# A change to a kernel

A Trainium2 kernel in raw Bass. Each change is traced through the code before it is run; then its result is given, and at the end why.

## The inputs

From the reference program:

~~~python
kernel_name = 'mk_gnn_preln_d4_gnn_r32_aa1ee0'
~~~

The reference program's inputs, by name, type and shape:

~~~text
x: float32 [625, 512]
src: int32 [10000]
dst: int32 [10000]
edge_attr_128: float32 [10000, 128]
edge_attr_4: float32 [10000, 4]
edge_attr_8: float32 [10000, 8]
edge_attr_8_n2: float32 [10000, 8]
edge_type_8: int32 [10000]
edge_weight: float32 [10000]
L0_gnn_Wqkv: float32 [512, 1536]
L0_gnn_bqkv: float32 [1536]
L0_gnn_Wo: float32 [512, 512]
L0_gnn_bo: float32 [512]
L0_gnn_ln1_g: float32 [512]
L0_gnn_ln1_b: float32 [512]
L0_gnn_W1: float32 [512, 2048]
L0_gnn_b1: float32 [2048]
L0_gnn_W2: float32 [2048, 512]
L0_gnn_b2: float32 [512]
L0_gnn_ln2_g: float32 [512]
L0_gnn_ln2_b: float32 [512]
L1_gnn_W_up0: float32 [128, 128]
L1_gnn_W_up1: float32 [128, 128]
L1_gnn_W_mlp1: float32 [8, 64]
L1_gnn_W_mlp2: float32 [64, 64]
L1_gnn_W_mlp3: float32 [64, 64]
L1_gnn_W_mlp4: float32 [64, 512]
L1_gnn_W_out0: float32 [256, 128]
L1_gnn_W_out1: float32 [256, 128]
L2_gnn_hk_W1: float32 [640, 512]
L2_gnn_hk_b1: float32 [512]
L2_gnn_hk_g: float32 [512]
L2_gnn_hk_be: float32 [512]
L2_gnn_hk_W2: float32 [512, 512]
L2_gnn_hk_b2: float32 [512]
L2_gnn_hv_W1: float32 [640, 512]
L2_gnn_hv_b1: float32 [512]
L2_gnn_hv_g: float32 [512]
L2_gnn_hv_be: float32 [512]
L2_gnn_hv_W2: float32 [512, 512]
L2_gnn_hv_b2: float32 [512]
L2_gnn_hq_W1: float32 [512, 512]
L2_gnn_hq_b1: float32 [512]
L2_gnn_hq_g: float32 [512]
L2_gnn_hq_be: float32 [512]
L2_gnn_hq_W2: float32 [512, 512]
L2_gnn_hq_b2: float32 [512]
L2_gnn_no_W1: float32 [1024, 512]
L2_gnn_no_b1: float32 [512]
L2_gnn_no_g: float32 [512]
L2_gnn_no_be: float32 [512]
L2_gnn_no_W2: float32 [512, 512]
L2_gnn_no_b2: float32 [512]
L3_gnn_W: float32 [512, 512]
L3_gnn_a_src: float32 [8, 64]
L3_gnn_a_dst: float32 [8, 64]
L3_gnn_et_emb: float32 [8, 8]
L3_gnn_ln_gamma: float32 [512]
L3_gnn_ln_beta: float32 [512]
~~~

## The kernel

This version passes the check below. Parts that the changes do not touch are left out, as marked.

~~~python
import math
from contextlib import ExitStack
import concourse.bass as bass
from concourse import mybir
F32 = mybir.dt.float32
I32 = mybir.dt.int32
BF16 = mybir.dt.bfloat16
ALU = mybir.AluOpType
ACT = mybir.ActivationFunctionType
AX = mybir.AxisListType
P = 128
NODES, D = 625, 512
NB = 5
EDGES = 10000
EP, EC = 125, 80
NT = EDGES // P + 1 + NB
# ... lines 17 to 22 stand in the diff
RW = RS + 128
F_SRC, F_DST, F_W, F_TYPE, F_A4, F_A8, F_A8N = 0, 1, 2, 3, 4, 8, 16
SEG = SLOTS // P
# ... lines 26 to 28 left out
class Env:
    pass
def hold(eng, *waits):
    waits = [(sem, value) for sem, value in waits if not (isinstance(value, int) and value <= 0)]
    for sem, value in waits:
        eng.wait_ge(sem, value)
    if waits:
        eng.nop(nofuse=True)
def turns(eng, n, body):
# ... lines 38 to 43 stand in the diff
    def __call__(self, ins):
        ins.then_inc(self.sem, 1)
        self.n += 1
    def settle(self):
        hold(self.eng, (self.sem, self.base + self.n))
# ... lines 49 to 61 left out
def ln_scalar(a, e, s, src, dst, func):
# ... lines 63 to 65 left out
    for b in range(NB):
        a.activation(dst[:, b, :], src[:, b, :], func, bias=e.nbias[:, b:b + 1],
                     scale=e.rstd[:, b:b + 1]).then_inc(s.normed, 1)
def ln_sems(e, name):
    s = Env()
    s.stats, s.aggr, s.vare, s.sd = e.sem(f"{name}_stats"), e.sem(f"{name}_aggr"), e.sem(f"{name}_vare"), e.sem(f"{name}_sd")
    s.rstd, s.norm, s.normed = e.sem(f"{name}_rstd"), e.sem(f"{name}_norm"), e.sem(f"{name}_normed")
# ... lines 73 to 77 left out
        def _(v):
            ln_vector(v, e, s, src)
        @block.scalar
        def _(a):
            ln_scalar(a, e, s, src, dst, func)
def node_linear(e, name, srcs, dstT, gb, funcT, lin, evac, ln=None):
    nc = e.nc
    s = ln_sems(e, name) if ln else None
    turned, copied = e.sem(f"{name}_turned"), e.sem(f"{name}_copied")
    summed, taken = e.sem(f"{name}_summed"), e.sem(f"{name}_taken")
# ... lines 88 to 90 left out
    R = 4
# ... lines 92 to 151 left out
    done = e.sem(f"{name}_stored")
    with e.nc.Block() as block:
        @block.sync
        def _(sp):
            for table, tile in pairs:
                sp.dma_start(table.rearrange("(b p) n -> p b n", p=P), tile).then_inc(done, 16)
            sp.wait_ge(done, 16 * len(pairs))
# ... lines 159 to 207 left out
            for tile, src in ((e.srcs, i["src"]), (e.dsts, i["dst"]), (e.kinds, i["edge_type_8"]), (e.weights, i["edge_weight"])):
# ... lines 209 to 217 left out
    fields = e.sem("fields")
    marked, used, cleared = e.sem("cnt_marked"), e.sem("cnt_used"), e.sem("cnt_cleared")
# ... lines 220 to 228 left out
            def turn(it):
                for u in range(U):
                    hold(v, (used, it * U + (u + 1)))
                    v.tensor_scalar(e.mark[:, u, :], e.nodeno[0:EP, :], e.dstf[:, bass.ds(it * U + u, 1)], None,
                                    ALU.is_equal).then_inc(marked, 1)
# ... lines 234 to 307 left out
    cols, gone = e.sem("rec_cols"), e.sem("rec_gone")
# ... lines 309 to 311 left out
            def turn(it):
                for u in range(U):
                    hold(a, (written[u], it * 16))
                    a.activation(e.recbuf[:, u, 0:RS], e.small[:, bass.ds(it * U + u, 1), :].rearrange("p a f -> p (a f)"), ACT.Copy).then_inc(staged, 1)
                    a.activation(e.recbuf[:, u, RS:RW], e.a128[:, bass.ds(it * U + u, 1), :].rearrange("p a f -> p (a f)"), ACT.Copy).then_inc(staged, 1)
# ... lines 317 to 336 left out
        def _(pe):
            pe.transpose(e.ps[0][0:NT, 0:P], e.dloc[:, :], e.ident[:, :]).then_inc(sv, 1)
# ... lines 339 to 418 left out
def segment_softmax(e, name, H, floor_zero):
    nc = e.nc
    io, sv = e.sem(f"{name}_io"), e.sem(f"{name}_steps")
    turned, ex = e.sem(f"{name}_turned"), e.sem(f"{name}_exp")
    W = H * SEG
# ... lines 424 to 430 left out
    with nc.Block() as block:
# ... lines 432 to 481 left out
        def _(a):
            a.wait_ge(ex, 1)
            a.activation(A, A, ACT.Exp).then_inc(ex, 1)
        @block.sync
        def _(sp):
            sp.dma_start(A3, e.rowd[0:H, 0:SLOTS].rearrange("h (p j) -> p h j", p=P)).then_inc(io, 16)
# ... lines 488 to 513 stand in the diff
        i = pe.transpose(ps[0:H, u * P:(u + 1) * P], lg[:, u, 0:H], e.ident[:, :])
    i.then_inc(turned, 1)
def split3(v, st, e, dst, src, width):
# ... lines 517 to 525 left out
def split_table(e, name, dst, src, width):
    with e.nc.Block() as block:
        @block.vector
        def _(v):
            split3(v, Steps(v, e.sem(f"{name}_split")), e, dst, src, width)
def at_destination(pe, e, ps, t, table, a, b):
    blk = pe.value_load(e.blki[0:1, bass.ds(t, 1)], min_val=0, max_val=NB - 1)
    for k in range(3):
        i = pe.matmul(ps, e.ohT[:, bass.ds(t * P, P)], table[:, bass.ds(blk, 1), k, a:b].rearrange("p a n -> p (a n)"),
# ... lines 535 to 576 stand in the diff
            def turn(it):
                hold(a, (turned, it + 1), (stored, it * 16))
                a.activation(e.rowb[0:H, :], e.ps[0][0:H, :], ACT.Copy).then_inc(rows, 1)
            turns(a, NI, turn)
        @block.sync
        def _(sp):
            def turn(it):
                hold(sp, (rows, it + 1))
                sp.dma_start(e.rowd[0:H, bass.ds(it * (U * P), U * P)], e.rowb[0:H, :]).then_inc(stored, 16)
            turns(sp, NI, turn)
            sp.wait_ge(stored, 16 * NI)
# ... lines 588 to 609 stand in the diff
                hold(a, (turned, it))
                a.dma_start(e.rowb[0:H, :], e.rowd2[0:H, bass.ds(it * (U * P), U * P)]).then_inc(rowin, 16)
                hold(a, (turned, it + 1))
                a.activation(e.wt[:, bass.ds(it * U, U), 0:H], e.ps[7][:, 0:U * H].rearrange("p (u h) -> p u h", u=U),
                             ACT.Copy).then_inc(wts, 1)
# ... lines 615 to 637 stand in the diff
                    i = pe.transpose(e.ps[7][:, u * H:(u + 1) * H], e.rowb[0:H, u * P:(u + 1) * P], e.ident[0:H, 0:H])
                i.then_inc(turned, 1)
            def sums(it):
                for u in range(U):
                    blk = pe.value_load(e.blki[0:1, bass.ds(it * U + u, 1)], min_val=0, max_val=NB - 1)
                    hold(pe, (oh, it * U + (u + 1)), (msg, it * U + (u + 1)))
                    pe.matmul(e.ps[6][:, bass.ds(blk * 16, H)], e.oh[:, u, :],
# ... lines 645 to 651 stand in the diff
            weights(0)
            turns(pe, NI - 1, turn)
            sums(NI - 1)
def divide_sums(e, name, H, guard, bias=None):
# ... lines 656 to 679 left out
def ffn(e):
    nc = e.nc
    M = 4 * D // P
    up, gel, down, got = e.sem("f_up"), e.sem("f_gelu"), e.sem("f_down"), e.sem("f_got")
    parts = ((0, 512), (512, NB * P))
    R = 3
# ... lines 686 to 730 left out
def l1_table(e):
    nc = e.nc
    turned, copied, summed, taken = (e.sem(f"u_{f}") for f in ("turned", "copied", "summed", "taken"))
    scale = 1.0 / math.sqrt(P) * SILU_2MOM / math.sqrt(64.0)
    with nc.Block() as block:
        @block.tensor
        def _(pe):
            for b in range(NB):
                if b >= 2:
                    pe.wait_ge(copied, b - 1)
                for c in range(4):
                    src = e.h[:, b, 0:P] if c == 0 else e.h[:, b, P:D].rearrange("p (u m) -> p m u", m=3)[:, c - 1, :]
# ... lines 743 to 753 left out
        def _(a):
            for b in range(NB):
                a.wait_ge(turned, b + 1)
                a.activation(e.hT[:, 0:4, b * P:(b + 1) * P], e.ps[b % 2].rearrange("p (c n) -> p c n", c=4),
                             ACT.Copy).then_inc(copied, 1)
        @block.vector
        def _(v):
            for b in range(NB):
                v.wait_ge(summed, b + 1)
                v.tensor_scalar(e.t0[:, b, :], e.ps[2 + b % 2][:, :], scale, None, ALU.mult).then_inc(taken, 1)
# ... lines 764 to 889 stand in the diff
        @block.vector
        def _(v):
            for b in range(NB):
                v.tensor_copy(dst[:, b, :], e.acc[:, b * D:(b + 1) * D]).then_inc(taken, 1)
            v.wait_ge(taken, NB)
def l1_out(e, first, second):
    nc = e.nc
    turned, copied, summed, taken = (e.sem(f"o_{f}") for f in ("turned", "copied", "summed", "taken"))
    scale = 1.0 / math.sqrt(2.0 * P) / 10.0
    with nc.Block() as block:
# ... lines 900 to 927 left out
        def _(v):
            for b in range(NB):
                v.wait_ge(summed, b + 1)
                ps = e.ps[2 + b % 2]
                v.scalar_tensor_tensor(out=e.x[:, b, 0:P], in0=ps[:, 0:P], scalar=scale, in1=e.x[:, b, 0:P],
                                       op0=ALU.mult, op1=ALU.add).then_inc(taken, 1)
                xv = e.x[:, b, P:D].rearrange("p (n m) -> p m n", m=3)
                v.scalar_tensor_tensor(out=xv, in0=ps[:, P:D].rearrange("p (m n) -> p m n", m=3), scalar=scale, in1=xv,
                                       op0=ALU.mult, op1=ALU.add).then_inc(taken, 1)
def l2_edges(e):
# ... lines 938 to 954 stand in the diff
            self.r = off % 2
    def steps_loop(eng, head, body, tail):
        head()
        def turn(it):
            for u in range(U):
                body(T(it, u + 2), T(it, u + 1), T(it, u), T(it, u + 3))
# ... lines 961 to 963 left out
        tail(T(0, NT - 1), T(0, NT - 2))
    with nc.Block() as block:
        @block.gpsimd
# ... lines 967 to 973 stand in the diff
                for u in range(U):
                    hold(sp, (vo, it * U + (u + 1)))
                    sp.dma_start(e.vd[bass.ds((it * U + u) * P, P), :], e.vout[:, u, :]).then_inc(vst[u], 16)
                    hold(sp, (rc, it * U + (u + 1)))
                    sp.dma_start(e.rowd[0:H, bass.ds((it * U + u) * P, P)], e.rowb[0:H, u * P:(u + 1) * P]).then_inc(rst[u], 16)
# ... lines 979 to 983 left out
        def _(pe):
# ... lines 985 to 987 left out
            def first(t):
# ... lines 989 to 997 left out
            def second(t):
# ... lines 999 to 1006 left out
            def row(t):
# ... lines 1008 to 1071 left out
        def _(v):
            def norms(t):
                at = t.n * LN
# ... lines 1075 to 1096 left out
            def product(t):
                at = t.n * (PR + 1)
                hold(v, (m2k, t.n + 1), (got[1][t.u], t.turn * 16 + 16), (rt, t.turn * U))
                v.tensor_tensor(e.prod[:, :], e.ps[5][:, :], e.qg[:, t.u, 0:D], ALU.mult).then_inc(lgr, 1)
                hold(v, (lgr, at + 1))
# ... lines 1102 to 1110 stand in the diff
                product(T(0, 0))
            def body(t1, t0, tb, t2):
                norms(t1)
                product(t0)
            def tail(t0, tb):
                product(t0)
            steps_loop(v, head, body, tail)
# ... lines 1118 to 1153 stand in the diff
                hold(a, (turned, it + 1), (stored, it * 16))
                a.activation(e.rowb[0:H, :], e.ps[0][0:H, :], ACT.Copy).then_inc(rows, 1)
            turns(a, NI, turn)
        @block.sync
        def _(sp):
            def turn(it):
                hold(sp, (rows, it + 1))
                sp.dma_start(e.rowd[0:H, bass.ds(it * (U * P), U * P)], e.rowb[0:H, :]).then_inc(stored, 16)
            turns(sp, NI, turn)
            sp.wait_ge(stored, 16 * NI)
def load(e, name, pairs, later=()):
    done = e.sem(f"{name}_loaded")
# ... lines 1166 to 1173 left out
def rows(w):
# ... lines 1175 to 1181 left out
def program(nc, i, out):
    ctx = ExitStack()
    e = Env()
    e.nc = nc
    with ctx:
        uses = {}
        def sb(name, shape, dt=F32, scope=ctx):
            uses[name] = uses.get(name, 0) + 1
            t = scope.enter_context(nc.sbuf_tensor(f"{name}_{uses[name]}", shape, dt))
            return t
        sems = Env()
        sems.scope, sems.held = ctx.enter_context(ExitStack()), []
        def sem(name):
            handle = sems.scope.enter_context(nc.semaphore(name))
# ... lines 1196 to 1203 stand in the diff
        e.landed = landed
        def renew():
            with nc.Block() as block:
                @block.gpsimd
                def _(g):
                    for handle in sems.held:
                        g.sem_clear(handle)
            sems.scope.close()
            sems.held.clear()
        def table(name, n, w):
# ... lines 1214 to 1216 left out
        e.h3d = table("h3d", 64, SLOTS)
# ... lines 1218 to 1220 left out
        e.vd = table("vd", SLOTS, D)
        e.tq = table("tq", NN, D)
        e.tv = table("tv", NN, D)
        e.ts = table("ts", NN, D)
        e.th = table("th", NN, D)
        e.tkv = table("tkv", NN, 2 * D)
        e.tq2 = table("tq2", NN, D + 16)
        e.tes = table("tes", NN, 8)
        e.dlocd = table("dlocd", NT, P)
        e.psum = ctx.enter_context(nc.psum_tensor("psum", [P, 8 * 512], F32))
        e.ps = [e.psum[:, k * 512:(k + 1) * 512] for k in range(8)]
        e.acc = e.psum[:, 0:ACC]
# ... lines 1233 to 1238 left out
        e.zeros = sb("zeros", [P, 512])
        e.lane = sb("lane", [P, P])
        e.srcI = sb("srcI", [P, NT], I32)
        e.dstI = sb("dstI", [P, NT], I32)
        e.blki = sb("blki", [P, NT], I32)
        e.dloc = sb("dloc", [P, NT])
# ... lines 1245 to 1248 left out
        e.srt = sb("srt", [P, NT, RS])
# ... lines 1250 to 1255 left out
        e.vare = sb("vare", [P, NB])
        e.sd = sb("sd", [P, NB])
# ... lines 1258 to 1262 left out
        e.lg = sb("lg", [P, U, 16])
        e.oh = sb("oh", [P, U, P])
# ... lines 1265 to 1290 left out
            e.base = sb("base", [P, NB * P], F32, sc)
# ... lines 1292 to 1297 left out
            e.blk = sb("blk", [P, NT], F32, sc)
# ... lines 1299 to 1317 left out
                def _(v):
                    v.tensor_copy(e.lowerb[:, :], e.lower[:, :]).then_inc(lowb, 1)
                    v.wait_ge(lowb, 1)
# ... lines 1321 to 1336 left out
            e.tk3 = sb("tk3", [P, NB, 3, D], BF16, s1)
# ... lines 1338 to 1382 left out
        with ExitStack() as sc:
# ... lines 1384 to 1386 left out
            e.Wm1 = sb("Wm1", [8, 64], F32, sc)
            e.Wm2 = sb("Wm2", [64, 64], F32, sc)
            e.Wm3 = sb("Wm3", [64, 64], F32, sc)
            e.Wm4 = sb("Wm4", [64, 512], F32, sc)
            e.Wo0 = sb("Wo0", [P, 2, P], F32, sc)
            e.Wo1 = sb("Wo1", [P, 2, P], F32, sc)
            e.fin = sb("fin", [P, U, 8], F32, sc)
            e.fT = sb("fT", [8, 512], F32, sc)
            e.hh1 = sb("hh1", [64, 512], F32, sc)
            e.hh2 = sb("hh2", [64, 512], F32, sc)
# ... lines 1397 to 1403 stand in the diff
                           (e.Wo0[:, :, :], rows(i["L1_gnn_W_out0"])), (e.Wo1[:, :, :], rows(i["L1_gnn_W_out1"]))])
            node_ln(e, "n1", e.x, e.h, ACT.Relu)
# ... lines 1406 to 1414 stand in the diff
        with ExitStack() as sc:
            e.hvb2 = sb("hvb2", [P, D], F32, sc)
# ... lines 1417 to 1473 left out
                    e.gkv = sb("gkv", [P, U, 2 * D], F32, s3)
                    e.qg = sb("qg", [P, U, D + 16], F32, s3)
# ... lines 1476 to 1507 left out
                    def _(v):
                        for b in range(NB):
                            v.tensor_tensor(e.x[:, b, :], e.x[:, b, :], e.h[:, b, :], ALU.add).then_inc(xh, 1)
                        v.wait_ge(xh, NB)
# ... lines 1512 to 1515 left out
        with ExitStack() as sc:
# ... lines 1517 to 1523 left out
            e.tes_ = sb("tes_", [P, NB, 8], F32, sc)
            e.ted_ = sb("ted_", [P, NB, 8], F32, sc)
# ... lines 1526 to 1533 stand in the diff
                           (e.asrc[:, :], spread(i["L3_gnn_a_src"].rearrange("h d -> (h d)"))),
                           (e.adst[:, :], spread(i["L3_gnn_a_dst"].rearrange("h d -> (h d)"))),
# ... lines 1536 to 1540 left out
                def _(pe):
                    for c in range(4):
                        for r in range(4):
                            k = pe.transpose(e.ps[c][:, r * P:(r + 1) * P], e.W3[:, r, c * P:(c + 1) * P], e.ident[:, :])
                        k.then_inc(wt_, 1)
                @block.vector
                def _(v):
                    for c in range(4):
                        v.wait_ge(wt_, c + 1)
                        v.tensor_copy(e.W3T[:, c, :], e.ps[c][:, :]).then_inc(wc_, 1)
# ... lines 1551 to 1570 left out
            fin = e.sem("fin")
            with nc.Block() as block:
                @block.vector
                def _(v):
                    for b in range(NB):
                        v.tensor_tensor(e.t0[:, b, :], e.t0[:, b, :], e.h[:, b, :], ALU.add).then_inc(fin, 1)
                    v.wait_ge(fin, NB)
            node_ln(e, "n4", e.t0, e.t1, ACT.Identity)
            stored = e.sem("stored")
            with nc.Block() as block:
# ... lines 1581 to 1591 left out
                def _(sp):
                    sp.wait_ge(fin, 4 * NB)
                    sp.dma_start(out[0:(NB - 1) * P, :].rearrange("(b p) n -> p b n", p=P), e.x[:, 0:NB - 1, :]).then_inc(stored, 16)
# ... lines 1595 to 1601 stand in the diff
        e.segA = sb("segA", [P, 16 * SEG], F32, scope)
        e.segF = sb("segF", [P, 16 * SEG], F32, scope)
# ... lines 1604 to 1619 left out
~~~

## The check

Each version is built for the chip and then run in the instruction-level simulator with its race detector on. The run must end, and the outputs must be finite and agree with the reference within bounds. A version can fail by a data race, a semaphore race, a deadlock, NaN or inf, wrong values, a read of memory that it has not written, or a refusal by the build. The simulator fills memory that was never written with NaN and refuses most reads of bytes that still belong to an earlier tile.

## Change 1, to the kernel above

~~~diff
--- before.py
+++ after.py
@@ -17,6 +17,8 @@
 U = 4
 NI = NT // U
 IS = 6
+RING = 2 * IS
+RT = RING // U
 SLOTS = NT * P
 PAD_NODE = NODES
 RS = 24
@@ -38,6 +40,12 @@
     body(0)
     with eng.Fori(1, n) as it:
         body(it)
+def ring_turns(eng, body):
+    for r in range(RT):
+        body(r, r, 0)
+    with eng.Fori(1, NI // RT) as big:
+        for r in range(RT):
+            body(big * RT + r, r, big)
 class Steps:
     def __init__(self, eng, sem, base=0):
         self.eng, self.sem, self.base, self.n = eng, sem, base, 0
@@ -488,26 +496,33 @@
             sp.wait_ge(ex, 2)
             sp.dma_start(e.rowd2[0:H, 0:SLOTS].rearrange("h (p j) -> p h j", p=P), A3).then_inc(io, 16)
             sp.wait_ge(io, 32)
-def gather_loop(g, e, name, fetches, free, got, extra=None):
+def gather_loop(g, e, name, fetches, free, got, extra=None, ring=RING, K=1):
     cols = e.sem(f"{name}_cols")
-    K, S = len(fetches), IS
+    F, S = len(fetches), IS
     def turn(it):
         for half in range(2):
             first = it * (2 * S) + half * S
+            hold(g, (free, first * K - S * K))
             for k, (index, table, buf) in enumerate(fetches):
                 g.tensor_copy(e.idx[:, k, half, :], index[:, bass.ds(first, S)]).then_inc(cols, 1)
-            hold(g, (cols, it * (2 * K) + (half + 1) * K))
+            hold(g, (cols, it * (2 * F) + (half + 1) * F))
             for j in range(S):
-                u = (half * S + j) % U
-                hold(g, (free, first + (j + 1)))
+                u = (half * S + j) % ring
+                hold(g, (free, first * K + (j + 1 - ring) * K))
                 for k, (index, table, buf) in enumerate(fetches):
                     g.indirect_dma_start(buf[:, u, :], None, table[:, :],
                                          bass.IndirectOffsetOnAxis(ap=e.idx[:, k, half, j:j + 1], axis=0)).then_inc(got[k][u], 16)
                 if extra:
                     extra(g, first + j, u)
     turns(g, NT // (2 * S), turn)
-def gather_sems(e, name, n):
-    return [e.landed() for k in range(n)]
+class RingRows:
+    def __init__(self, e):
+        self.sems, self.base = e.ring_landed, e.ring_base.count
+        e.ring_base.count += 16 * (NT // RING)
+    def of_turn(self, r, big):
+        return [self.of_tile(r * U + u, big) for u in range(U)]
+    def of_tile(self, slot, big):
+        return (self.sems[slot], big * 16 + (self.base + 16))
 def row_transposes(pe, e, it, lg, H, lg_ready, ps, row_free, turned):
     hold(pe, (lg_ready, it + 1), (row_free, it))
     for u in range(U):
@@ -535,42 +550,46 @@
                       start=(k == 0), stop=(k == 2))
     return i
 def logits_l0(e):
-    H = 8
+    H, BANKS = 8, 6
     nc = e.nc
-    got = gather_sems(e, "a0", 1)
-    free, turned, rows, keys = e.sem("a0_free"), e.sem("a0_turned"), e.sem("a0_rows"), e.sem("a0_keys")
-    stored = e.sem("a0_stored")
+    got = RingRows(e)
+    turned, rows, keys, stored = e.sem("a0_turned"), e.sem("a0_rows"), e.sem("a0_keys"), e.sem("a0_stored")
     ready, summed, multiplied = e.sem("a0_ready"), e.sem("a0_summed"), e.sem("a0_multiplied")
+    def bank(r, u):
+        return e.ps[1 + (r * U + u) % BANKS]
     with nc.Block() as block:
         @block.gpsimd
         def _(g):
-            gather_loop(g, e, "a0", [(e.srcI, e.tq, e.gb0)], free, got)
-        @block.vector
-        def _(v):
-            v.sem_inc(free, U)
-            def turn(it):
+            gather_loop(g, e, "a0", [(e.srcI, e.tq, e.gb0)], multiplied, [got.sems])
+        @block.vector
+        def _(v):
+            def turn(it, r, big):
                 for u in range(U):
-                    hold(v, (got[0][u], it * 16 + 16), (keys, it * U + (u + 1)), (summed, it))
-                    v.tensor_tensor(e.gb2[:, u, :], e.gb0[:, u, :], e.ps[1 + u][:, :], ALU.mult).then_inc(multiplied, 1)
-                    hold(v, (multiplied, it * U + (u + 1)))
-                    v.sem_inc(free, 1)
-                hold(v, (turned, it))
+                    hold(v, got.of_tile(r * U + u, big), (keys, it * U + (u + 1)), *([(summed, it)] if u == 0 else []))
+                    v.tensor_tensor(e.gb2[:, u, :], e.gb0[:, r * U + u, :], bank(r, u)[:, :], ALU.mult).then_inc(multiplied, 1)
+                hold(v, (multiplied, it * U + U), (turned, it))
                 v.tensor_reduce(e.lg[:, :, 0:H], e.gb2[:, :, :].rearrange("p u (h d) -> p u h d", h=H), AX.X,
                                 ALU.add).then_inc(summed, 1)
                 hold(v, (summed, it + 1))
                 v.tensor_tensor(e.lg[:, :, 0:H], e.lg[:, :, 0:H], e.asum[:, bass.ds(it * U, U), :], ALU.add).then_inc(ready, 1)
-            turns(v, NI, turn)
+            ring_turns(v, turn)
         @block.tensor
         def _(pe):
-            def keys_of(it):
+            def keys_of(it, r):
                 for u in range(U):
-                    hold(pe, (multiplied, it * U - (U - 1 - u)))
-                    at_destination(pe, e, e.ps[1 + u][:, :], it * U + u, e.tk3, 0, D).then_inc(keys, 1)
-            def turn(it):
-                keys_of(it + 1)
+                    hold(pe, (multiplied, it * U + (u + 1 - BANKS)))
+                    at_destination(pe, e, bank(r, u)[:, :], it * U + u, e.tk3, 0, D).then_inc(keys, 1)
+            def turn(it, r):
+                keys_of(it + 1, (r + 1) % RT)
                 row_transposes(pe, e, it, e.lg, H, ready, e.ps[0], rows, turned)
-            keys_of(0)
-            turns(pe, NI - 1, turn)
+            keys_of(0, 0)
+            for r in range(RT):
+                turn(r, r)
+            with pe.Fori(1, NI // RT - 1) as big:
+                for r in range(RT):
+                    turn(big * RT + r, r)
+            for r in range(RT - 1):
+                turn(NI - RT + r, r)
             row_transposes(pe, e, NI - 1, e.lg, H, ready, e.ps[0], rows, turned)
         @block.scalar
         def _(a):
@@ -588,22 +607,22 @@
 def weighted_sums(e, name, H, table):
     DH = D // H
     nc = e.nc
-    got = gather_sems(e, name, 1) if table is not None else [[e.sem(f"{name}_got{u}") for u in range(U)]]
-    free, rowin, wts = e.sem(f"{name}_free"), e.sem(f"{name}_rowin"), e.sem(f"{name}_weights")
+    got = RingRows(e) if table is not None else [e.sem(f"{name}_got{r}") for r in range(RT)]
+    used, rowin, wts = e.sem(f"{name}_used"), e.sem(f"{name}_rowin"), e.sem(f"{name}_weights")
     turned, oh, msg = e.sem(f"{name}_turned"), e.sem(f"{name}_marks"), e.sem(f"{name}_msgs")
     with nc.Block() as block:
         if table is not None:
             @block.gpsimd
             def _(g):
-                gather_loop(g, e, name, [(e.srcI, table, e.gb0)], free, got)
+                gather_loop(g, e, name, [(e.srcI, table, e.gb0)], msg, [got.sems])
         else:
             @block.sync
             def _(sp):
-                def turn(it):
-                    for u in range(U):
-                        hold(sp, (free, it * U + (u + 1)))
-                        sp.dma_start(e.gb0[:, u, :], e.vd[bass.ds((it * U + u) * P, P), :]).then_inc(got[0][u], 16)
-                turns(sp, NI, turn)
+                def turn(it, r, big):
+                    hold(sp, (msg, (it - RT + 1) * U))
+                    sp.dma_start(e.gb0[:, r * U:(r + 1) * U, :],
+                                 e.vd[bass.ds(it * (U * P), U * P), :].rearrange("(u p) n -> p u n", p=P)).then_inc(got[r], 16)
+                ring_turns(sp, turn)
         @block.scalar
         def _(a):
             def turn(it):
@@ -615,23 +634,22 @@
             turns(a, NI, turn)
         @block.vector
         def _(v):
-            def turn(it):
-                hold(v, (wts, it + 1))
+            def turn(it, r, big):
+                hold(v, (wts, it + 1), *([(got[r], big * 16 + 16)] if table is None else []))
                 for u in range(U):
-                    hold(v, (got[0][u], it * 16 + 16), (free, it * U + (u + 1)))
+                    hold(v, *([got.of_tile(r * U + u, big)] if table is not None else []), (used, it * U + (u + 1 - U)))
                     v.tensor_scalar(e.oh[:, u, :], e.lane[:, :], e.dloc[:, bass.ds(it * U + u, 1)], None,
                                     ALU.is_equal).then_inc(oh, 1)
                     v.tensor_tensor(e.gb2[:, u, :].rearrange("p (h d) -> p h d", h=H),
-                                    e.gb0[:, u, :].rearrange("p (h d) -> p h d", h=H),
+                                    e.gb0[:, r * U + u, :].rearrange("p (h d) -> p h d", h=H),
                                     e.wt[:, bass.ds(it * U + u, 1), 0:H].rearrange("p a h -> p h a").to_broadcast([P, H, DH]),
                                     ALU.mult).then_inc(msg, 1)
-            turns(v, NI, turn)
+            ring_turns(v, turn)
         @block.tensor
         def _(pe):
             for b in range(NB):
                 pe.matmul(e.acc[:, b * D:(b + 1) * D], e.zeros[:, 0:P], e.zeros[:, :], start=True, stop=True)
             pe.matmul(e.ps[6][:, :], e.zeros[:, 0:P], e.zeros[:, :], start=True, stop=True)
-            pe.sem_inc(free, U)
             def weights(it):
                 hold(pe, (rowin, it * 16 + 16), (wts, it))
                 for u in range(U):
@@ -645,7 +663,7 @@
                               e.wt[:, bass.ds(it * U + u, 1), 0:H].rearrange("p a h -> p (a h)"), start=False, stop=True,
                               skip_group_check=True)
                     pe.matmul(e.acc[:, bass.ds(blk * D, D)], e.oh[:, u, :], e.gb2[:, u, :], start=False, stop=True,
-                              skip_group_check=True).then_inc(free, 1)
+                              skip_group_check=True).then_inc(used, 1)
             def turn(it):
                 weights(it + 1)
                 sums(it)
@@ -764,126 +782,203 @@
 SILU_2MOM = 1.679177
 def l1_mlp(e):
     nc = e.nc
-    stored = e.sem("m_stored")
-    sems = {f: e.sem(f"m_{f}") for f in ("fin", "ft", "ftc", "mm1", "a1", "mm2", "a2", "mm3", "a3")}
+    stored, fin, ft, ftc, mm1, a1, mm2, a2, mm3, a3 = (
+        e.sem(f"m_{f}") for f in ("stored", "fields", "turned", "copied", "mm1", "a1", "mm2", "a2", "mm3", "a3"))
+    def steps(eng, stages):
+        top = max(lead for lead, stage in stages)
+        def step(s, all_of_them=False):
+            for lead, stage in stages:
+                if all_of_them or 0 <= s + lead < NI:
+                    stage(s + lead)
+        for s in range(-top, 1):
+            step(s)
+        with eng.Fori(1, NI - top) as s:
+            step(s, True)
+        for s in range(NI - top, NI):
+            step(s)
     with nc.Block() as block:
         @block.scalar
         def _(a):
-            def turn(it):
-                hold(a, (sems["ft"], it))
-                a.activation(e.fin[:, :, :], e.srt[:, bass.ds(it * U, U), F_A8:F_A8 + 8], ACT.Copy).then_inc(sems["fin"], 1)
-                hold(a, (sems["ft"], it + 1), (sems["mm1"], it))
-                a.activation(e.fT[0:8, :], e.ps[0][0:8, :], ACT.Copy).then_inc(sems["ftc"], 1)
-                hold(a, (sems["mm1"], it + 1), (sems["mm2"], it))
-                a.activation(e.hh1[0:64, :], e.ps[1][0:64, :], ACT.Silu, scale=1.0 / math.sqrt(8.0)).then_inc(sems["a1"], 1)
-                hold(a, (sems["mm2"], it + 1), (sems["mm3"], it))
-                a.activation(e.hh2[0:64, :], e.ps[2][0:64, :], ACT.Silu, scale=SILU_2MOM / 8.0).then_inc(sems["a2"], 1)
-                hold(a, (sems["mm3"], it + 1), (stored, it * 16))
-                a.activation(e.h3[0:64, :], e.ps[3][0:64, :], ACT.Silu, scale=SILU_2MOM / 8.0).then_inc(sems["a3"], 1)
-            turns(a, NI, turn)
+            def fields(t):
+                hold(a, (ft, t))
+                a.activation(e.fin[:, :, :], e.srt[:, bass.ds(t * U, U), F_A8:F_A8 + 8], ACT.Copy).then_inc(fin, 1)
+            def turned(t):
+                hold(a, (ft, t + 1), (mm1, t))
+                a.activation(e.fT[0:8, :], e.ps[0][0:8, :], ACT.Copy).then_inc(ftc, 1)
+            def silu(t, done, used, ps, dst, by, signal):
+                hold(a, (done, t + 1), used)
+                a.activation(dst[0:64, :], ps[0:64, :], ACT.Silu, scale=by).then_inc(signal, 1)
+            steps(a, [(0, lambda t: silu(t, mm3, (stored, t * 16), e.ps[3], e.h3, SILU_2MOM / 8.0, a3)),
+                      (1, lambda t: silu(t, mm2, (mm3, t), e.ps[2], e.hh2, SILU_2MOM / 8.0, a2)),
+                      (2, lambda t: silu(t, mm1, (mm2, t), e.ps[1], e.hh1, 1.0 / math.sqrt(8.0), a1)),
+                      (3, turned), (4, fields)])
         @block.sync
         def _(sp):
             def turn(it):
-                hold(sp, (sems["a3"], it + 1))
+                hold(sp, (a3, it + 1))
                 sp.dma_start(e.h3d[:, bass.ds(it * (U * P), U * P)], e.h3[0:64, :]).then_inc(stored, 16)
             turns(sp, NI, turn)
             sp.wait_ge(stored, 16 * NI)
         @block.tensor
         def _(pe):
-            def turn(it):
-                hold(pe, (sems["fin"], it + 1), (sems["ftc"], it))
+            def turn_fields(t):
+                hold(pe, (fin, t + 1), (ftc, t))
                 for u in range(U):
                     i = pe.transpose(e.ps[0][0:8, u * P:(u + 1) * P], e.fin[:, u, :], e.ident[:, :])
-                i.then_inc(sems["ft"], 1)
-                hold(pe, (sems["ftc"], it + 1), (sems["a1"], it))
-                pe.matmul(e.ps[1][0:64, :], e.Wm1[0:8, :], e.fT[0:8, :], start=True, stop=True).then_inc(sems["mm1"], 1)
-                hold(pe, (sems["a1"], it + 1), (sems["a2"], it))
-                pe.matmul(e.ps[2][0:64, :], e.Wm2[0:64, :], e.hh1[0:64, :], start=True, stop=True).then_inc(sems["mm2"], 1)
-                hold(pe, (sems["a2"], it + 1), (sems["a3"], it))
-                pe.matmul(e.ps[3][0:64, :], e.Wm3[0:64, :], e.hh2[0:64, :], start=True, stop=True).then_inc(sems["mm3"], 1)
-            turns(pe, NI, turn)
-def l1_pass(e, name, second):
-    nc = e.nc
-    got = gather_sems(e, name, 1)
-    free, w, msg = (e.sem(f"{name}_{f}") for f in ("free", "w", "msg"))
-    hr = [e.sem(f"{name}_hid{u}") for u in range(U)]
-    scaled = e.sem(f"{name}_scaled")
-    W4 = e.Wm4[0:64, :].rearrange("p (a b n) -> p a b n", a=2, b=2)[:, :, 1 if second else 0, :]
-    K = 6 if second else 3
-    def y(t, m):
-        return e.srt[:, bass.ds(t, 1), F_A4 + m:F_A4 + m + 1].rearrange("p a f -> p (a f)")
-    with nc.Block() as block:
+                i.then_inc(ft, 1)
+            def layer(t, units, taken, ps, w, src, signal):
+                hold(pe, (units, t + 1), (taken, t))
+                pe.matmul(ps[0:64, :], w, src, start=True, stop=True).then_inc(signal, 1)
+            steps(pe, [(0, lambda t: layer(t, a2, a3, e.ps[3], e.Wm3[0:64, :], e.hh2[0:64, :], mm3)),
+                       (1, lambda t: layer(t, a1, a2, e.ps[2], e.Wm2[0:64, :], e.hh1[0:64, :], mm2)),
+                       (2, lambda t: layer(t, ftc, a1, e.ps[1], e.Wm1[0:8, :], e.fT[0:8, :], mm1)),
+                       (3, turn_fields)])
+def l1_first(e, name):
+    got = RingRows(e)
+    w, marked, msg, used = (e.sem(f"{name}_{f}") for f in ("w", "marked", "msg", "used"))
+    hr = [e.sem(f"{name}_hid{k}") for k in range(2)]
+    W = e.Wm4[0:64, :].rearrange("p (a b n) -> p a b n", a=2, b=2)[:, :, 0, :]
+    with e.nc.Block() as block:
         @block.gpsimd
         def _(g):
-            gather_loop(g, e, name, [(e.srcI, e.ts, e.gb0)], free, got)
+            gather_loop(g, e, name, [(e.srcI, e.ts, e.gb0)], msg, [got.sems], K=2)
         @block.sync
         def _(sp):
+            hidden_units(sp, e, hr, w)
+        @block.vector
+        def _(v):
+            def turn(it, r, big):
+                for u in range(U):
+                    t, slot, ps = it * U + u, r * U + u, e.ps[5 + u // 2][:, u % 2 * 2 * P:]
+                    hold(v, got.of_tile(slot, big), (w, it * 2 + (u // 2 + 1)), (used, t + (1 - U)))
+                    v.tensor_scalar(e.oh[:, u, :], e.lane[:, :], e.dloc[:, bass.ds(t, 1)], edge_y(e, t, 0), ALU.is_equal,
+                                    ALU.mult).then_inc(marked, 1)
+                    v.tensor_tensor(e.gb2[:, u, 0:P], e.gb0[:, slot, 0:P], ps[:, 0:P], ALU.mult).then_inc(msg, 1)
+                    v.tensor_tensor(e.gb2[:, u, P:D].rearrange("p (m n) -> p m n", m=3),
+                                    e.gb0[:, slot, P:D].rearrange("p (m n) -> p m n", m=3),
+                                    ps[:, None, P:2 * P].to_broadcast([P, 3, P]), ALU.mult).then_inc(msg, 1)
+            ring_turns(v, turn)
+        @block.tensor
+        def _(pe):
+            for b in range(NB):
+                pe.matmul(e.acc[:, b * D:(b + 1) * D], e.zeros[:, 0:P], e.zeros[:, :], start=True, stop=True)
+            def pair_sums(it, k):
+                for u in (2 * k, 2 * k + 1):
+                    blk = pe.value_load(e.blki[0:1, bass.ds(it * U + u, 1)], min_val=0, max_val=NB - 1)
+                    hold(pe, (marked, it * U + (u + 1)), (msg, it * (2 * U) + 2 * (u + 1)))
+                    pe.matmul(e.acc[:, bass.ds(blk * D, D)], e.oh[:, u, :], e.gb2[:, u, :], start=False, stop=True,
+                              skip_group_check=True).then_inc(used, 1)
+            radial_and_sums(pe, e, W, hr, w, msg, 4, pair_sums)
+def l1_second(e, name):
+    got = RingRows(e)
+    w, marked, w2s0, d0, d1, d2, msg, scaled, used = (
+        e.sem(f"{name}_{f}") for f in ("w", "marked", "w2s0", "dot0", "dot1", "dot2", "msg", "scaled", "used"))
+    hr = [e.sem(f"{name}_hid{k}") for k in range(2)]
+    W = e.Wm4[0:64, :].rearrange("p (a b n) -> p a b n", a=2, b=2)[:, :, 1, :]
+    PAIRS = RING // 2
+    with e.nc.Block() as block:
+        @block.gpsimd
+        def _(g):
+            gather_loop(g, e, name, [(e.srcI, e.ts, e.gb0)], d2, [got.sems])
+        @block.sync
+        def _(sp):
+            hidden_units(sp, e, hr, w)
+        @block.scalar
+        def _(a):
             def turn(it):
                 for u in range(U):
-                    hold(sp, (free, it * U + (u + 1)))
-                    sp.dma_start(e.h3r[0:64, u, :], e.h3d[:, bass.ds((it * U + u) * P, P)]).then_inc(hr[u], 16)
-            turns(sp, NI, turn)
-        @block.scalar
-        def _(a):
-            if second:
-                def turn(it):
-                    for u in range(U):
-                        hold(a, (msg, it * (K * U) + (K * u + 2)))
-                        for m in range(3):
-                            i = a.activation(e.gb2[:, u, m * P:(m + 1) * P], e.t2[:, u, :], ACT.Copy,
-                                             scale=y(it * U + u, m + 1))
-                        i.then_inc(scaled, 1)
-                turns(a, NI, turn)
-        @block.vector
-        def _(v):
-            def turn(it):
-                for u in range(U):
-                    t = it * U + u
-                    at = it * (K * U) + K * u
-                    hold(v, (got[0][u], it * 16 + 16), (free, it * U + (u + 1)), (w, it * U + (u + 1)))
-                    ps = e.ps[5 + u % 3]
-                    s0, s1 = e.gb0[:, u, 0:P], e.gb0[:, u, P:D]
-                    if not second:
-                        v.tensor_scalar(e.oh[:, u, :], e.lane[:, :], e.dloc[:, bass.ds(t, 1)], y(t, 0), ALU.is_equal,
-                                        ALU.mult).then_inc(msg, 1)
-                        v.tensor_tensor(e.gb2[:, u, 0:P], s0, ps[:, 0:P], ALU.mult).then_inc(msg, 1)
-                        v.tensor_tensor(e.gb2[:, u, P:D].rearrange("p (m n) -> p m n", m=3),
-                                        s1.rearrange("p (m n) -> p m n", m=3),
-                                        ps[:, None, P:2 * P].to_broadcast([P, 3, P]), ALU.mult).then_inc(msg, 1)
+                    hold(a, (w2s0, it * 2 + (u // 2 + 1)), (used, it * U + (u + 1 - U)))
+                    for m in range(3):
+                        i = a.activation(e.gb2[:, u, m * P:(m + 1) * P], e.t2[:, u, :], ACT.Copy,
+                                         scale=edge_y(e, it * U + u, m + 1))
+                    i.then_inc(scaled, 1)
+            turns(a, NI, turn)
+        @block.vector
+        def _(v):
+            class Pair:
+                def __init__(self, big, k):
+                    k, big = k % PAIRS, big + k // PAIRS
+                    self.n, self.t, self.slot, self.big = big * PAIRS + k, big * RING + 2 * k, 2 * k, big
+                    self.u, self.ps = 2 * k % U, e.ps[5 + k % 2].rearrange("p (t n) -> p t n", t=2)
+            def begin(p):
+                hold(v, got.of_tile(p.slot, p.big), got.of_tile(p.slot + 1, p.big), (w, p.n + 1), (used, p.t + (2 - U)),
+                     (scaled, p.t + (2 - U)))
+                for j in range(2):
+                    v.tensor_scalar(e.oh[:, p.u + j, :], e.lane[:, :], e.dloc[:, bass.ds(p.t + j, 1)], None,
+                                    ALU.is_equal).then_inc(marked, 1)
+                v.tensor_tensor(e.t2[:, p.u:p.u + 2, :], e.gb0[:, p.slot:p.slot + 2, 0:P], p.ps[:, :, 0:P],
+                                ALU.mult).then_inc(w2s0, 1)
+            def dot(p, m, before, signal):
+                if m == 0:
+                    hold(v, (msg, p.n - 1))
+                else:
+                    hold(v, (before, p.t + 2))
+                for j in range(2):
+                    row = e.gb0[:, p.slot + j, (m + 1) * P:(m + 2) * P]
+                    if m == 0:
+                        i = v.tensor_scalar(e.dot[:, p.u + j, 0, :], row, edge_y(e, p.t + j, 1), None, ALU.mult)
                     else:
-                        v.tensor_scalar(e.oh[:, u, :], e.lane[:, :], e.dloc[:, bass.ds(t, 1)], None,
-                                        ALU.is_equal).then_inc(msg, 1)
-                        v.tensor_tensor(e.t2[:, u, :], s0, ps[:, 0:P], ALU.mult).then_inc(msg, 1)
-                        v.tensor_scalar(e.dot[:, 0, :], s1[:, 0:P], y(t, 1), None, ALU.mult).then_inc(msg, 1)
-                        hold(v, (msg, at + 3))
-                        v.scalar_tensor_tensor(out=e.dot[:, 1, :], in0=s1[:, P:2 * P], scalar=y(t, 2), in1=e.dot[:, 0, :],
-                                               op0=ALU.mult, op1=ALU.add).then_inc(msg, 1)
-                        hold(v, (msg, at + 4))
-                        v.scalar_tensor_tensor(out=e.dot[:, 2, :], in0=s1[:, 2 * P:3 * P], scalar=y(t, 3), in1=e.dot[:, 1, :],
-                                               op0=ALU.mult, op1=ALU.add).then_inc(msg, 1)
-                        hold(v, (msg, at + 5))
-                        v.scalar_tensor_tensor(out=e.gb2[:, u, 3 * P:D], in0=e.dot[:, 2, :], scalar=1.0 / math.sqrt(3.0),
-                                               in1=ps[:, P:2 * P], op0=ALU.mult, op1=ALU.mult).then_inc(msg, 1)
-            turns(v, NI, turn)
+                        i = v.scalar_tensor_tensor(out=e.dot[:, p.u + j, m, :], in0=row, scalar=edge_y(e, p.t + j, m + 1),
+                                                   in1=e.dot[:, p.u + j, m - 1, :], op0=ALU.mult, op1=ALU.add)
+                    i.then_inc(signal, 1)
+            def finish(p):
+                hold(v, (d2, p.t + 2))
+                v.scalar_tensor_tensor(out=e.gb2[:, p.u:p.u + 2, 3 * P:D], in0=e.dot[:, p.u:p.u + 2, 2, :],
+                                       scalar=1.0 / math.sqrt(3.0), in1=p.ps[:, :, P:2 * P],
+                                       op0=ALU.mult, op1=ALU.mult).then_inc(msg, 1)
+            def step(p, q):
+                dot(p, 1, d0, d1)
+                if q:
+                    begin(q)
+                dot(p, 2, d1, d2)
+                if q:
+                    dot(q, 0, None, d0)
+                finish(p)
+            begin(Pair(0, 0))
+            dot(Pair(0, 0), 0, None, d0)
+            for k in range(PAIRS):
+                step(Pair(0, k), Pair(0, k + 1))
+            with v.Fori(1, NT // RING - 1) as big:
+                for k in range(PAIRS):
+                    step(Pair(big, k), Pair(big, k + 1))
+            last = NT // RING - 1
+            for k in range(PAIRS):
+                step(Pair(last, k), Pair(last, k + 1) if k + 1 < PAIRS else None)
         @block.tensor
         def _(pe):
             for b in range(NB):
                 pe.matmul(e.acc[:, b * D:(b + 1) * D], e.zeros[:, 0:P], e.zeros[:, :], start=True, stop=True)
-            pe.sem_inc(free, U)
-            def turn(it):
-                def radial(u):
-                    hold(pe, (hr[u], it * 16 + 16), (msg, it * (K * U) + (K if u == 3 else 0)))
-                    pe.matmul(e.ps[5 + u % 3][:, 0:2 * P], e.h3r[0:64, u, :], W4, start=True, stop=True).then_inc(w, 1)
-                for u in range(3):
-                    radial(u)
-                for u in range(U):
+            def pair_sums(it, k):
+                for u in (2 * k, 2 * k + 1):
                     blk = pe.value_load(e.blki[0:1, bass.ds(it * U + u, 1)], min_val=0, max_val=NB - 1)
-                    hold(pe, (msg, it * (K * U) + K * (u + 1)), *([(scaled, it * U + (u + 1))] if second else []))
+                    hold(pe, (marked, it * U + (u + 1)), (msg, it * 2 + (k + 1)), (scaled, it * U + (u + 1)))
                     pe.matmul(e.acc[:, bass.ds(blk * D, D)], e.oh[:, u, :], e.gb2[:, u, :], start=False, stop=True,
-                              skip_group_check=True).then_inc(free, 1)
-                    if u == 0:
-                        radial(3)
-            turns(pe, NI, turn)
+                              skip_group_check=True).then_inc(used, 1)
+            radial_and_sums(pe, e, W, hr, w, msg, 1, pair_sums)
+def edge_y(e, t, m):
+    return e.srt[:, bass.ds(t, 1), F_A4 + m:F_A4 + m + 1].rearrange("p a f -> p (a f)")
+def hidden_units(sp, e, hr, w):
+    def turn(it):
+        for k in range(2):
+            hold(sp, (w, it * 2 + (k - 1)))
+            sp.dma_start(e.h3r[0:64, 2 * k:2 * k + 2, :],
+                         e.h3d[:, bass.ds((it * 2 + k) * (2 * P), 2 * P)].rearrange("c (t p) -> c t p", p=P)).then_inc(hr[k], 16)
+    turns(sp, NI, turn)
+def radial_and_sums(pe, e, W, hr, w, msg, per_pair, pair_sums):
+    def radial(it, k):
+        hold(pe, (hr[k], it * 16 + 16), (msg, (it * 2 + (k - 1)) * per_pair))
+        for j in range(2):
+            i = pe.matmul(e.ps[5 + k][:, j * 2 * P:(j + 1) * 2 * P], e.h3r[0:64, 2 * k + j, :], W, start=True, stop=True)
+        i.then_inc(w, 1)
+    def turn(it):
+        for k in range(2):
+            pair_sums(it, k)
+            radial(it + 1, k)
+    for k in range(2):
+        radial(0, k)
+    turns(pe, NI - 1, turn)
+    for k in range(2):
+        pair_sums(NI - 1, k)
 def take_sums(e, name, dst):
     taken = e.sem(f"{name}_taken")
     with e.nc.Block() as block:
@@ -938,17 +1033,16 @@
     H, HD = 16, 32
     nc = e.nc
     name = "e2"
-    got = gather_sems(e, name, 2)
+    got = [e.landed() for k in range(2)]
     egot = e.landed()
     vst = [e.sem(f"{name}_vst{u}") for u in range(U)]
     rst = [e.sem(f"{name}_rst{u}") for u in range(U)]
-    (free, ta, eac, m1, added, st, vare, sdr, norm, xnr, tx, rl, m2k, m2v, vo, lgr, rt, rc) = (
-        e.sem(f"{name}_{f}") for f in ("free", "ta", "eac", "m1", "added", "steps", "vare", "sd", "norm", "xn", "tx",
+    (ta, eac, m1, added, st, vare, sdr, norm, xnr, tx, rl, m2k, m2v, vo, lgr, rt, rc) = (
+        e.sem(f"{name}_{f}") for f in ("ta", "eac", "m1", "added", "steps", "vare", "sd", "norm", "xn", "tx",
                                        "relu", "m2k", "m2v", "vout", "logits", "rowt", "rowc"))
     M1 = e.psum[:, 512:1536]
     LN = 10
     PR = 2
-    qd, qt = e.sem("e2_qd"), e.sem("e2_qt")
     class T:
         def __init__(self, it, off):
             self.n, self.u, self.turn = it * U + off, off % U, it + off // U
@@ -967,7 +1061,8 @@
         def _(g):
             def attr(g, t, u):
                 g.dma_start(e.ea[:, u, :], e.rec[bass.ds(t * P, P), RS:RW]).then_inc(egot[u], 16)
-            gather_loop(g, e, name, [(e.srcI, e.tkv, e.gkv), (e.dstI, e.tq2, e.qg)], free, got, attr)
+            gather_loop(g, e, name, [(e.srcI, e.tkv, e.gkv), (e.dstI, e.tq2, e.qg)], lgr, got, attr,
+                        ring=U, K=PR + 1)
         @block.sync
         def _(sp):
             def turn(it):
@@ -1102,9 +1197,6 @@
                 v.tensor_reduce(e.lg[:, t.u, 0:H], e.prod.rearrange("p (h d) -> p h d", h=H), AX.X, ALU.add).then_inc(lgr, 1)
                 hold(v, (lgr, at + 2))
                 v.tensor_tensor(e.lg[:, t.u, 0:H], e.lg[:, t.u, 0:H], e.qg[:, t.u, D:D + H], ALU.add).then_inc(lgr, 1)
-                hold(v, (lgr, at + 3))
-                v.sem_inc(free, 1)
-            v.sem_inc(free, U)
             def head():
                 norms(T(0, 0))
                 norms(T(0, 1))
@@ -1118,36 +1210,40 @@
 def logits_l3(e):
     H = 8
     nc = e.nc
-    got = gather_sems(e, "a3", 1)
+    got = RingRows(e)
     stored = e.sem("a3_stored")
-    free, turned, rows, ready, st, dests = (e.sem(f"a3_{f}") for f in ("free", "turned", "rows", "ready", "steps", "dests"))
+    turned, rows, ready, added, leaked, dests = (
+        e.sem(f"a3_{f}") for f in ("turned", "rows", "ready", "added", "leaked", "dests"))
     with nc.Block() as block:
         @block.gpsimd
         def _(g):
-            gather_loop(g, e, "a3", [(e.srcI, e.tes, e.sg)], free, got)
-        @block.vector
-        def _(v):
-            v.sem_inc(free, U)
-            def turn(it):
-                for u in range(U):
-                    hold(v, (got[0][u], it * 16 + 16), (dests, it + 1), (turned, it))
-                    v.tensor_tensor(e.lg2[:, u, :], e.sg[:, u, :], e.ps[1][:, u * H:(u + 1) * H], ALU.add).then_inc(st, 1)
-                    hold(v, (st, it * 5 + (u + 1)))
-                    v.sem_inc(free, 1)
+            gather_loop(g, e, "a3", [(e.srcI, e.tes, e.sg)], added, [got.sems])
+        @block.vector
+        def _(v):
+            def turn(it, r, big):
+                hold(v, *got.of_turn(r, big), (dests, it + 1))
+                v.tensor_tensor(e.lg2[:, :, :], e.sg[:, r * U:(r + 1) * U, :],
+                                e.ps[1][:, 0:U * H].rearrange("p (u h) -> p u h", u=U),
+                                ALU.add).then_inc(added, U)
+                hold(v, (added, it * U + U))
                 v.scalar_tensor_tensor(out=e.lg3[:, :, :], in0=e.lg2[:, :, :], scalar=0.2, in1=e.lg2[:, :, :],
-                                       op0=ALU.mult, op1=ALU.max).then_inc(st, 1)
-                hold(v, (st, it * 5 + 5))
+                                       op0=ALU.mult, op1=ALU.max).then_inc(leaked, 1)
+                hold(v, (leaked, it + 1), (turned, it))
                 v.tensor_tensor(e.lg[:, :, 0:H], e.lg3[:, :, :], e.fac[:, bass.ds(it * U, U), :], ALU.mult).then_inc(ready, 1)
-            turns(v, NI, turn)
+            ring_turns(v, turn)
         @block.tensor
         def _(pe):
-            def turn(it):
-                hold(pe, (st, it * 5))
+            def destinations(it):
+                hold(pe, (added, it * U))
                 for u in range(U):
                     i = at_destination(pe, e, e.ps[1][:, u * H:(u + 1) * H], it * U + u, e.ted3, 0, H)
                 i.then_inc(dests, 1)
+            def turn(it):
+                destinations(it + 1)
                 row_transposes(pe, e, it, e.lg, H, ready, e.ps[0], rows, turned)
-            turns(pe, NI, turn)
+            destinations(0)
+            turns(pe, NI - 1, turn)
+            row_transposes(pe, e, NI - 1, e.lg, H, ready, e.ps[0], rows, turned)
         @block.scalar
         def _(a):
             def turn(it):
@@ -1196,8 +1292,11 @@
             sems.held.append(handle)
             return handle
         e.sem = sem
-        sems.landed = [ctx.enter_context(nc.semaphore(f"landed{k}")) for k in range(12 * U)]
+        sems.landed = [ctx.enter_context(nc.semaphore(f"landed{k}")) for k in range(6 * U)]
         sems.lent = 0
+        e.ring_landed = [ctx.enter_context(nc.semaphore(f"ring_landed{u}")) for u in range(RING)]
+        e.ring_base = Env()
+        e.ring_base.count = 0
         def landed():
             sems.lent += U
             return sems.landed[sems.lent - U:sems.lent]
@@ -1397,7 +1496,7 @@
             e.h3 = sb("h3", [64, U * P], F32, sc)
             e.h3r = sb("h3r", [64, U, P], F32, sc)
             e.t2 = sb("t2", [P, U, P], F32, sc)
-            e.dot = sb("dot", [P, 3, P], F32, sc)
+            e.dot = sb("dot", [P, U, 3, P], F32, sc)
             e.dT = sb("dT", [P, 8, NB * P], F32, sc)
             load(e, "w1", [(e.Wup0[:, :], i["L1_gnn_W_up0"]), (e.Wup1[:, :], i["L1_gnn_W_up1"]), (e.Wm1[:, :], i["L1_gnn_W_mlp1"]),
                            (e.Wm2[:, :], i["L1_gnn_W_mlp2"]), (e.Wm3[:, :], i["L1_gnn_W_mlp3"]), (e.Wm4[:, :], i["L1_gnn_W_mlp4"]),
@@ -1406,9 +1505,9 @@
             l1_table(e)
             store_table(e, "t1", [(e.ts, e.t0[:, :, :])])
             l1_mlp(e)
-            l1_pass(e, "p1", False)
+            l1_first(e, "p1")
             take_sums(e, "p1", e.h)
-            l1_pass(e, "p2", True)
+            l1_second(e, "p2")
             take_sums(e, "p2", e.t0)
             l1_out(e, e.h, e.t0)
         renew()
@@ -1526,8 +1625,7 @@
             e.t1 = sb("t1", [P, NB, D], F32, sc)
             e.ted3 = sb("ted3", [P, NB, 3, 8], BF16, sc)
             e.rest = sb("rest", [P, NB, 8], F32, sc)
-            e.sg = sb("sg", [P, U, 8], F32, sc)
-            e.dg = sb("dg", [P, U, 8], F32, sc)
+            e.sg = sb("sg", [P, RING, 8], F32, sc)
             e.lg2 = sb("lg2", [P, U, 8], F32, sc)
             e.lg3 = sb("lg3", [P, U, 8], F32, sc)
             load(e, "w3", [(e.W3[:, :, :], rows(i["L3_gnn_W"])),
@@ -1595,7 +1693,7 @@
                     sp.dma_start(out[(NB - 1) * P:NODES, :], e.x[0:NODES - (NB - 1) * P, NB - 1, :]).then_inc(stored, 16)
                     sp.wait_ge(stored, 32)
 def edge_buffers(e, sb, scope, rows_too=True):
-    e.gb0 = sb("gb0", [P, U, D], F32, scope)
+    e.gb0 = sb("gb0", [P, RING, D], F32, scope)
     e.gb2 = sb("gb2", [P, U, D], F32, scope)
     if rows_too:
         e.wt = sb("wt", [P, NT, 16], F32, scope)
~~~

### Trace

1. Hunks, in order.
 - Constants RING and RT, with NT = 78+1+5 = 84, NI = 21, RING = 12, RT = 3.
 - `ring_turns`: unrolls three turns per trip, trips 0..6.
 - `gather_loop`: ring and K arguments, `free` now the consumer's own count. RingRows: 12 persistent semaphores with a running base.
 - `logits_l0`: 12-slot gb0, six key banks (ps[1]..ps[6]), free removed.
 - `weighted_sums`: 12-slot gb0, one DMA per turn from vd, semaphore `used`.
 - `l1_mlp`: five software-pipelined stages. `l1_pass` split into `l1_first` and `l1_second`, working in pairs on banks 5 and 6.
 - `l2_edges`: free replaced by lgr with K = 3. qd and qt dropped.
 - `logits_l3`: ring sg, one add per turn with `then_inc(added, U)`, destinations prefetched.
 - Allocation: landed 48 to 24, ring_landed 12, dot four times larger, sg 12 slots, dg dropped, gb0 12 slots.

2. `gather_loop`. Can an index half be overwritten while gathers read it? Half 0 of trip 1 (first = 12) waits `free >= 6`: tiles 0..5, the old users of that half, have landed and been consumed. Half 1 waits for 12, covering tiles 6..11. Slot u for tile 12 is 0, waiting 12+1-12 = 1: tile 0 consumed. On trip 0 every value is at most 0 and `hold` drops it. The last trip has first = 72 and 78, ending at tile 83. Closed for K = 1; K only scales the counts.

3. RingRows. Each of 12 semaphores gets 7 gathers of 16, so 112, and the base advances by `16 * (NT // RING)` = 112. The first wait of a use is base+16, the last base+112. Two gathers in flight on one semaphore would break the count, which the Trainium skill warns about under DMA semaphores. Slot reuse waits on the consumer, which itself waited for the full increment, so only one is in flight. `renew` clears only `sems.held`, where these are not listed, so the running base stays true.

4. `logits_l0`, vector. Tile t uses bank 1+t%6; 12 is a multiple of 6, so r and u alone give it. Tensor waits `multiplied >= t-5`, so tile t-6 has been read. Tile 6: waits 1. Tile 83: waits 78. Tensor turns run 0..2, 3..17, 18 and 19, then the final transpose of 20; keys reach 20. `summed` is waited at u = 0 only, but later tiles follow it on the same queue. lg is rewritten after `(turned, it)`. A cycle? keys_of(it+1) at u = 3 needs multiplied 4·it+2, from products whose keys came one turn earlier. No cycle.

5. `weighted_sums`. Sync turn 3 waits msg >= (3-2)·4 = 4: turn 0's slots are read. `(u p) n -> p u n` puts tile u's row p on partition p, as before. got[r] reaches 16 per trip and vector waits `big * 16 + 16`. Vector tile 4 waits used >= 1, protecting oh and gb2 slot 0. Removing `pe.sem_inc(free, U)` removes only an initial allowance, now given by negative values; zeroing of acc still precedes the sums on TensorE, where matmuls complete in order.

6. `l1_mlp`. Scalar steps run s = -4..0, 1..16, 17..20; tensor -3..0, 1..17, 18..20, so each stage sees t = 0..20. Tensor step -2: mm1(0) needs ftc 1, turn_fields(1) needs fin 2 and ftc 1; scalar step -3 gives both. Scalar step -2 needs mm1 1 and ft 2, given by tensor step -2. In the middle, tensor step s needs scalar step s-1 and scalar step s needs tensor step s; no cycle. Overwrites: fT waits mm1 >= t, hh1 mm2 >= t, hh2 mm3 >= t, h3 stored 16t, and each bank its reader. Scales are unchanged.

7. `l1_first`. Two msg per tile, K = 2, per_pair = 4. Pair n loads h3r after w >= n-1. Its radial waits 4(n-1), so pair n-2 has left bank 5+n%2. Two `start=True` matmuls share the bank at columns 0..255 and 256..511; the second clears bits, not data, and nothing accumulates there. Vector reads `u%2*2*P`, 0 or 256. The acc sums wait marked and both msg. Closed.

8. `l1_second`. Pair: t = 12·big+2k, u = 2k%4, bank 5+k%2; k = 6 becomes the next trip's pair 0. Trips 0, 1..5 and 6 cover 42 pairs. `i.then_inc(signal, 1)` sits inside the j loop, so d0, d1 and d2 count tiles and `p.t + 2` is exact. begin waits used and scaled >= t-2, freeing oh, gb2 and t2 of t-4 and t-3. dot plane 0 of pair n waits msg >= n-1; finish(n-2) is issued earlier, so no cycle. Planes carry y1, y2, y3 as before.

9. Does d2 release gb0 while begin's product into t2 still reads columns 0..127? That read comes earlier on VectorE's strict FIFO, and several waited instructions stand between it and d2 of that pair. `scaled` already rests on the last of three ScalarE operations in the same manner. Bank 5+k has a second cover: tensor waits scaled, which follows w2s0. begin(q) needs the radial of pair n+1, which needs msg >= n from finish(p-1), issued before. No deadlock shown.

10. `l2_edges`. Three lgr per product: tile t waits 3(t-3), so product t-4 is whole. The old release also followed the third lgr. The dropped hold at at+3 guarded nothing on prod, whose reader was awaited at at+2. Any lines using free, qd or qt elsewhere are left out.

11. `logits_l3`. destinations(it+1) waits added 4(it+1), so ps[1] is read before it is rewritten. lg2 is rewritten after leaked. Is lg3 overwritten while the previous multiply reads it? The wait on added is met by an add issued after that multiply on the in-order VectorE queue, so the multiply has finished. lg waits turned. Is `.then_inc(added, U)` legal? The Trainium skill's overview says compute semaphores increment by 1; no printed compute instruction uses 4, though `sem_inc(free, U)` did as a sequencer operation. Whether the builder rejects it is not shown; a risk remains.

12. Space. landed: six borrowers leave (l0, two weighted sums, two l1 passes, l3), 12-6 = 6 groups, matching `6 * U`. gb0 grows 16 KiB and dot 4.5 KiB per partition; the total cannot be formed from the printed lines.

13. Weighing. No printed count, bank or loop fails. The riskiest new access is the early release of gb0 by d2, closed by VectorE order and the waits between. Left open are the increment of 4 and the unformed space total, both build matters. The forecast is a pass.

Verdict before the run: it passes the check (chance of passing: 75 in 100).

### Result

The version passed the check.

## Why change 1 passed

A near version failed with a data race:

~~~text
RaceCondition: Single-core race (core 0)
WRITE(idx_1) without proper synchronization with prior op READ(idx_1) that updates ring_landed0 to 16, but this WRITE only waited on ring_landed0 >= 0.
Prior Instruction I-1268 :  PL DMACopy out=[dt.float32@gb0_1_set:[[6144, 128], [1, 512]]] in=[dt.float32@d_tq_set:[[512, 640], [1, 512]], dt.int32@idx_1_set:[[24, 128], [1, 1]], R[Pool_last_index_1266]] queue=qPoolDynamic mode=Copy oob_is_err=True cce_op=AluOpType.bypass single_packet=False ant_dge_precooked=False  update:S[ring_landed0]+=16
[cut]
~~~

From that version to this one:

~~~diff
--- before.py
+++ after.py
@@ -503,4 +503,5 @@
         for half in range(2):
             first = it * (2 * S) + half * S
+            hold(g, (free, first * K - S * K))
             for k, (index, table, buf) in enumerate(fetches):
                 g.tensor_copy(e.idx[:, k, half, :], index[:, bass.ds(first, S)]).then_inc(cols, 1)
~~~

The easiest break was the reuse of an `e.idx` half. A gather reads its index column while the DMA runs, and with a 12-slot ring the slot wait `(free, first * K + (j + 1 - ring) * K)` is at most 0 for tiles 0 to 11 when K is 1. In `logits_l0`, Pool could therefore reach the trip 1 copy into half 0 (first = 12) having waited for no gather to land.

The near version lacks `hold(g, (free, first * K - S * K))`. Its message pairs WRITE(idx_1) with I-1268, the gather from `d_tq` into `gb0_1` that raises `ring_landed0` to 16, while the write waited only for 0. The write is likely that trip 1 `tensor_copy`; its id is not printed.

With the line, the copy waits for `multiplied` >= 6. Each of those products first held `got.of_tile`, the gather's full 16, so the gathers of tiles 0 to 5 have landed. The rule that the full increment shows a DMA complete is the Trainium skill's DMA page; the demand for an ordering wait is the message's.

In the old kernel, `hold(g, (free, first + (j + 1)))` with a grant of U made tile 11 wait for 8 consumed tiles, which covered half 0.

The trace in hindsight. Step 2 decided it: it asked about the index half and closed it with the added line's wait of 6, although step 13 ranked another access riskier.

Step 2 is false for `l2_edges` in "On trip 0 every value is at most 0", and its "K only scales the counts" is not enough there: the ring is 4 as well, so tile 4 waits 3 and tile 11 waits 24. Step 10 has the right formula.

Step 12's "two weighted sums" rests on callers left out, and step 10's remark on any leftover uses of `free`, `qd` and `qt` on unprinted lines.

The pass settles that the builder takes `.then_inc(added, U)`, that the space fits, and that the checker accepts the release of `gb0` through `d2`. No chip run is shown.

To carry over. When a gather's data ring is deepened, check separately that any index buffer its DMAs read is rewritten only after those DMAs have landed; the longer ring may remove the wait that covered it.
